# A change to a kernel

A Trainium2 kernel in raw Bass. Each change is traced through the code before it is run; then its result is given, and at the end why.

## The inputs

From the reference program:

~~~python
kernel_name = 'mk_adj_resnorm_d4_adj_r2_cb04d1'
~~~

The reference program's inputs, by name, type and shape:

~~~text
x: float32 [5000, 128]
adj: float32 [5000, 5000]
L0_gnn_h0: float32 [5000, 128]
L0_gnn_y: float32 [5000, 16]
L1_gnn_W1: float32 [64, 128]
L1_gnn_W2: float32 [64, 64]
L1_gnn_W3: float32 [64, 128]
L1_gnn_U1: float32 [2, 128, 128]
L1_gnn_U2: float32 [2, 128, 128]
L1_gnn_ln_g: float32 [128]
L1_gnn_ln_b: float32 [128]
L2_gnn_W: float32 [128, 128]
L2_gnn_a_l: float32 [4, 32]
L2_gnn_a_r: float32 [4, 32]
L2_gnn_bias: float32 [128]
L3_gnn_W: float32 [128, 128]
L3_gnn_a: float32 [256, 1]
L3_gnn_w_ih: float32 [384, 128]
L3_gnn_w_hh: float32 [384, 128]
L3_gnn_b_ih: float32 [384]
L3_gnn_b_hh: float32 [384]
~~~

## The kernel

This version passes the check below. Parts that the changes do not touch are left out, as marked.

~~~python
from contextlib import ExitStack
import concourse.bass as bass
from concourse import mybir
F32 = mybir.dt.float32
BF16 = mybir.dt.bfloat16
I32 = mybir.dt.int32
ALU = mybir.AluOpType
ACT = mybir.ActivationFunctionType
AX = mybir.AxisListType
N = 5000
F = 128
P = 125
NB = N // P
FA = F + 1
GC = 4
GW = GC * P
NG = NB // GC
PIECES = 5
PC = NB // PIECES
CLASSES = 16
ATT = 64
H = 4
D = F // H
DA = D + 1
# ... lines 25 to 30 left out
VW = NB * FA
VA, VB, VC, VD = 0, VW, 2 * VW, 3 * VW
XT = 4 * VW
KT = XT + N
EB = KT + N
RING = EB + 2 * N
SCR = RING + N
ARENA = SCR + N // 2
# ... lines 39 to 41 left out
HB = ERB + H * N
HALF = N // 2
STEPS = [2.0 ** (8.0 / 2 ** k) for k in range(8)]
WINDOW = 24
DEPTH = 3
SLACK = 1e-6
TINY = 1e-37
BISECTIONS = 3
# ... lines 50 to 57 stand in the diff
        ident = ctx.enter_context(nc.sbuf_tensor("ident", [128, 128], F32))
        wt = ctx.enter_context(nc.sbuf_tensor("wt", [128, 2300], F32))
        turned = ctx.enter_context(nc.sbuf_tensor("turned", [P, 2, GW], F32))
        cols = ctx.enter_context(nc.sbuf_tensor("cols", [128, 416], F32))
        icols = ctx.enter_context(nc.sbuf_tensor("icols", [128, 8], I32))
        pair = ctx.enter_context(nc.sbuf_tensor("pair", [128, 2 * NB * H], F32))
        chosen = ctx.enter_context(nc.sbuf_tensor("chosen", [128, DEPTH, ATT + 2], F32))
        row_ids = ctx.enter_context(nc.sbuf_tensor("row_ids", [128, 4], I32))
        ps = ctx.enter_context(nc.psum_tensor("ps", [128, 8, 512], F32))
        def rows(at, width, parts=P):
            return arena[0:parts, at:at + width]
        def nodes(at, width):
            return arena[0:P, at:at + NB * width].rearrange("p (b f) -> p b f", b=NB)
        def per_row(col, width=F):
            return col.broadcast_to([P, NB, width])
        def spread(row):
            return row.unsqueeze(1).broadcast_to([P, NB, F])
        def layer_norm(v, y, sq, stat, s_var, s_std, n):
            mean, var = stat[:, 0:NB], stat[:, NB:2 * NB]
# ... lines 77 to 80 left out
            v.tensor_tensor(y, y, per_row(mean), ALU.subtract)
# ... lines 82 to 93 left out
        ONES, TOTALS = wt[0:P, 1664:1664 + P], wt[0:P, 1800:1800 + F]
# ... lines 95 to 98 left out
        stat = cols[0:P, 0:2 * NB]
        recip = cols[0:P, 80:80 + NB * H]
        el = cols[0:P, 240:240 + NB * H]
        with nc.semaphore("s_zero") as s_zero, nc.semaphore("s_x") as s_x, nc.semaphore("s_id") as s_id, \
                nc.Block() as block:
            @block.gpsimd
            def _(g):
                g.memset(ident[:, :], 0.0).then_inc(s_zero, 1)
# ... lines 107 to 111 left out
            def _(sp):
                sp.dma_start(nodes(VA, FA)[:, :, 0:F], nat(x)).then_inc(s_x, 16)
                sp.dma_start(nodes(VC, FA)[:, :, 0:F], nat(h0)).then_inc(s_x, 16)
# ... lines 115 to 123 left out
                for k in range(4):
                    sp.dma_start(arena[32 * k:32 * k + CLASSES, XT:XT + N], yT).then_inc(s_x, 16)
# ... lines 126 to 131 left out
        with ExitStack() as c0:
            sem = lambda n: c0.enter_context(nc.semaphore("l0_" + n))
            SLOTS, QUAD = 5, 4
            PER = NB // QUAD
            QUADS = NG * PER
            QW = QUAD * GW
            loaded = [sem(f"loaded{q}") for q in range(SLOTS)]
            s_gram, s_weights, s_abs, s_added = sem("gram"), sem("weights"), sem("abs"), sem("added")
            s_agg, s_norm, s_agg_kept, s_norm_kept = sem("agg"), sem("norm"), sem("agg_kept"), sem("norm_kept")
            ring = rows(EB, SLOTS * QW, 128)
# ... lines 142 to 149 left out
            def _(sp):
                for q in range(QUADS):
# ... lines 152 to 155 left out
                    sp.dma_start(ring[:, (q % SLOTS) * QW:(q % SLOTS + 1) * QW],
                                 adj_wide[s * 128:(s + 1) * 128, i * QW:(i + 1) * QW])\
                      .then_inc(loaded[q % SLOTS], 16)
            @block.tensor
            def _(pe):
# ... lines 161 to 168 left out
                def aggregate(q):
# ... lines 170 to 173 left out
                    for k in range(QUAD):
                        c = i * QUAD + k
                        mm = pe.matmul(agg(s), nodes(VA, FA)[:, c, 0:F], quad(q)[:, k * GW:(k + 1) * GW],
                                       start=(c == 0), stop=(c == NB - 1))
                    mm.then_inc(s_agg, 1)
                def sum_weights(s):
# ... lines 180 to 182 left out
                    for c in range(GC):
                        for k in range(QUAD):
                            at = k * GW + c * P
                            mm = pe.matmul(norm(s)[:, c:c + 1], mag_sum(s)[:, at:at + P],
                                           nodes(VA, FA)[:, 0, F:FA], start=(k == 0), stop=(k == QUAD - 1))
                    mm.then_inc(s_norm, 1)
# ... lines 189 to 197 left out
            def _(v):
                def weights(q):
                    v.wait_ge(loaded[q % SLOTS], 16 * (q // SLOTS + 1))
# ... lines 201 to 221 left out
            def _(a):
                def keep(s):
                    a.wait_ge(s_agg, (s + 1) * PER)
                    a.activation(rows(KT + s * GW, GW, F), agg(s), ACT.Copy).then_inc(s_agg_kept, 1)
                    a.wait_ge(s_norm, s + 1)
                    a.activation(stat[:, s * GC:(s + 1) * GC], norm(s), ACT.Copy).then_inc(s_norm_kept, 1)
# ... lines 228 to 235 left out
        with nc.semaphore("l0_back") as s_back, nc.semaphore("l0_copied") as s_copied, nc.Block() as block:
            @block.tensor
            def _(pe):
                for g in range(NG):
                    if g >= 2:
                        pe.wait_ge(s_copied, g - 1)
                    for c in range(GC):
                        o = (g * GC + c) * P
                        mm = pe.transpose(ps[0:P, g % 2, c * F:(c + 1) * F], rows(KT + o, P, F), ident[:, :])
# ... lines 245 to 252 left out
        def finish_layer(name, prepare, scratch_at, target):
            with nc.semaphore(name + "_var") as s_var, nc.semaphore(name + "_std") as s_std, \
                    nc.semaphore(name + "_done") as s_done, nc.semaphore(name + "_out") as s_out, \
# ... lines 256 to 264 left out
                def _(a):
                    a.wait_ge(s_var, 1)
                    a.activation(stat[:, NB:2 * NB], stat[:, NB:2 * NB], ACT.Sqrt).then_inc(s_std, 1)
                @block.sync
                def _(sp):
                    sp.wait_ge(s_done, 1)
                    sp.dma_start(nat(x_saved), y).then_inc(s_out, 16)
                    sp.wait_ge(s_out, 16)
# ... lines 273 to 289 left out
        def transposed(src, width, dst):
            past = banks["used"]
            banks["used"] += NG
            with nc.Block() as block:
                @block.tensor
                def _(pe):
                    for g in range(NG):
                        if g >= 2:
                            pe.wait_ge(s_emptied, past + g - 1)
                        for c in range(GC):
                            mm = pe.transpose(ps[0:F, g % 2, c * P:(c + 1) * P],
                                              nodes(src, width)[:, g * GC + c, 0:F], ident[0:P, 0:P])
                        mm.then_inc(s_filled, 1)
                @block.scalar
                def _(a):
                    for g in range(NG):
                        a.wait_ge(s_filled, past + g + 1)
                        a.activation(rows(dst + g * GW, GW, F), ps[0:F, g % 2, 0:GW], ACT.Copy)\
                         .then_inc(s_emptied, 1)
        def keys_and_queries(name):
            with nc.semaphore(name + "_p") as s_p, nc.semaphore(name + "_v") as s_v, \
                    nc.semaphore(name + "_q") as s_q, nc.Block() as block:
# ... lines 312 to 325 left out
                def _(a):
                    for g in range(NG):
# ... lines 328 to 330 left out
                        a.activation(half_q, ps[0:ATT, 1, 0:GW], ACT.Copy).then_inc(s_v, 1)
                        a.wait_ge(s_q, g + 1)
                        a.activation(arena[ATT:2 * ATT, KT + g * GW:KT + (g + 1) * GW],
                                     ps[0:ATT, 2, 0:GW], ACT.Copy).then_inc(s_v, 1)
        own_queries = arena[0:P, EB:EB + NB * (ATT + 2)].rearrange("p (b f) -> p b f", b=NB)
        places = rows(SCR, NB).bitcast(I32)
        def keys_and_arranged_queries(name):
            with ExitStack() as c3:
                sem = lambda n: c3.enter_context(nc.semaphore(f"{name}_{n}"))
                s_first, s_key, s_half, s_second = sem("first"), sem("key"), sem("half"), sem("second")
                s_own, s_step, s_sum, s_ids, s_zero = sem("own"), sem("step"), sem("sum"), sem("ids"), sem("zero")
# ... lines 342 to 358 left out
                def _(pe):
                    for g in range(NG):
# ... lines 361 to 372 left out
                        for c in range(GC):
                            mm = pe.matmul(ps[0:P, 3 + g % 2, c * ATT:(c + 1) * ATT], half_q[:, c * P:(c + 1) * P],
                                           wt[0:ATT, 128:192], start=True, stop=True)
                        mm.then_inc(s_second, 1)
# ... lines 377 to 383 left out
                def _(a):
                    for g in range(NG):
                        a.wait_ge(s_first, 2 * g + 1)
                        a.activation(rows(KT + g * GW, GW, ATT), ps[0:ATT, g % 2, 0:GW], ACT.Copy).then_inc(s_key, 1)
# ... lines 388 to 390 left out
                        a.activation(half_q, ps[0:ATT, 2, 0:GW], ACT.Copy).then_inc(s_half, 1)
# ... lines 392 to 396 left out
                def _(v):
# ... lines 398 to 409 left out
                    v.tensor_copy(own_queries[:, :, ATT:ATT + 1], spot.unsqueeze(2))
                    v.wait_ge(s_sum, 1)
                    v.tensor_scalar(limit, ps[0:P, 5, 0:1], LIGHT / N, None, ALU.mult)
# ... lines 413 to 430 left out
                    v.drain()
                    v.tensor_tensor(behind, behind, spot, ALU.subtract)
                    v.drain()
                    v.tensor_tensor(behind, behind, light, ALU.mult)
                    v.drain()
                    v.tensor_tensor(spot, spot, behind, ALU.add)
# ... lines 437 to 456 stand in the diff
                CANDS = 8 * N // span
                cands = [wt[0:P, 1336:1336 + CANDS], pair[0:P, 0:CANDS], cols[0:P, 80:80 + CANDS]]
                neg_max = [cols[0:P, 400 + k:401 + k] for k in range(DEPTH)]
                total = [cols[0:P, 404 + k:405 + k] for k in range(DEPTH)]
                windows = wt[0:P, 1656:1656 + CANDS]
                flags = wt[0:P, 1976:1980]
                zeros = wt[0:P, 1980:1980 + WINDOW]
                merged, mergedT = wt[0:32, 2024:2056], wt[0:32, 2056:2088]
                vals = wt[0:P, 2100:2100 + WINDOW]
                sums = wt[0:P, 2124:2125 + WINDOW]
                limits = wt[0:P, 2150:2150 + WINDOW]
                counts = wt[0:P, 2174:2174 + WINDOW]
                needles = wt[0:P, 2198:2198 + WINDOW]
                small = wt[0:P, 2222:2282]
                scratch = rows(SCR, HALF)
                dump = rows(SCR, HALF).bitcast(BF16)
                rank, equal = (rows(at, HALF // 2).bitcast(mybir.dt.int16) for at in (SCR, SCR + HALF // 2))
# ... lines 474 to 491 stand in the diff
                            sp.wait_ge(s_placed, 16 * NB)
                        if b >= DEPTH:
                            sp.wait_ge(s_query_turned, b - DEPTH + 1)
# ... lines 495 to 509 stand in the diff
                        for b in range(NB):
                            gp.indirect_dma_start(out=q_saved, out_offset=bass.IndirectOffsetOnAxis(ap=places[:, b:b + 1], axis=0),
                                                  in_=own_queries[:, b, 0:ATT + 1], in_offset=None).then_inc(s_placed, 16)
                        def read_ids(b):
                            k = b % DEPTH
                            gp.wait_ge(chosen_in[k], 16 * (b // DEPTH + 1))
                            if b >= DEPTH:
                                gp.wait_ge(s_scattered, 16 * (b - DEPTH + 1))
                            gp.tensor_copy(row_ids[0:P, k:k + 1], chosen[0:P, k, ATT:ATT + 1]).then_inc(s_ids, 1)
                        def scatter(b):
                            k = b % DEPTH
                            gp.wait_ge(s_ids, b + 1)
                            gp.wait_ge(s_out, b + 2)
                            gp.indirect_dma_start(out=att_saved, out_offset=bass.IndirectOffsetOnAxis(ap=row_ids[0:P, k:k + 1], axis=0),
                                                  in_=nodes(raw_attend, FA)[:, b, :], in_offset=None).then_inc(s_scattered, 16)
                        read_ids(0)
                        read_ids(1)
                        for b in range(NB):
                            if b + 2 < NB:
                                read_ids(b + 2)
                            scatter(b)
# ... lines 531 to 630 stand in the diff
                                     accum_out=total[par]).then_inc(s_exp, 1)
                    def take(b):
                        for g in range(NG):
                            a.wait_ge(s_turn, b * NG + g + 1)
                            if g >= 2:
                                a.wait_ge(s_used, b * NG + g - 1)
# ... lines 637 to 676 stand in the diff
                    goal, cut, lo_hi, found, reach, base, gain = (
                        small[:, 0:1], small[:, 1:2], small[:, 2:4], small[:, 4:5], small[:, 5:6],
                        small[:, 6:7], small[:, 7:8])
                    lo, hi = small[:, 2:3], small[:, 3:4]
                    halves, mid, mass = small[:, 8:10], small[:, 10:11], small[:, 11:12]
# ... lines 682 to 686 left out
                    ordinal = small[:, 24:24 + WINDOW]
                    is_open = flags[0:P, 0:1].bitcast(I32)
                    verdicts, dropped_count, dropped = small[:, 48:54], small[:, 54:55], windows[:, 0:8 * rounds]
# ... lines 690 to 695 left out
                    for k in range(WINDOW):
# ... lines 697 to 699 left out
                    def maxima(b, par):
                        for g in range(NG):
                            v.wait_ge(s_copied, b * NG + g + 1 + NG)
                            v.sem_inc(s_begun, 1)
# ... lines 704 to 820 left out
                    def candidates_up_to_hi(w, cand):
                        for half in range(2):
# ... lines 823 to 826 left out
                            for c in range(HALF // span):
                                at = 8 * (half * HALF // span + c)
# ... lines 829 to 910 left out
                    def keep(par):
# ... lines 912 to 919 left out
                        with v.If(ties > 0):
                            at = 8 if rounds > 1 else 0
                            v.match_replace(w, needles[:, at:at + 8], w, 0.0)
# ... lines 923 to 925 left out
                    def step(b, u, ahead=True):
                        w, cand = work[u], cands[u]
                        if ahead:
                            maxima(b + 1, (u + 1) % DEPTH)
                        v.wait_ge(s_cand, b + 1)
                        v.wait_ge(s_exp, b + 1)
                        v.memset(gain, 0.0)
                        v.drain()
                        search(u)
                        first = worst()
                        with v.If(first > 2):
                            mass_above(cand, windows, hi, base)
                            with v.Fori(0, REFINE_ROUNDS[0]):
                                second = worst()
                                with v.If(second > 2):
                                    with v.Fori(0, REFINE_ROUNDS[1]):
                                        more = worst()
                                        with v.If(more > 2):
# ... lines 944 to 958 stand in the diff
                    for g in range(NG):
                        if g >= 2:
                            pe.wait_ge(s_a, g - 1)
# ... lines 962 to 971 stand in the diff
                    for g in range(NG):
                        v.wait_ge(s_m, g + 1)
                        hs = nodes(h_at, FA)[:, g * GC:(g + 1) * GC, 0:F]
                        v.tensor_tensor(hs, hs, ps[0:P, g % 2, :].rearrange("p (c f) -> p c f", c=GC),
                                        ALU.add).then_inc(s_a, 1)
# ... lines 977 to 981 left out
        def copy_stage(name, pairs):
            with nc.semaphore(name + "_c") as s_c, nc.Block() as block:
                @block.sync
                def _(sp):
                    for dst, src in pairs:
                        sp.dma_start(dst, src).then_inc(s_c, 16)
                    sp.wait_ge(s_c, 16 * len(pairs))
        def normalise(*ats):
            def body(v):
                for at in ats:
                    r = recip[:, 0:NB]
                    v.tensor_copy(r.unsqueeze(2), nodes(at, FA)[:, :, F:FA])
                    v.drain()
                    v.reciprocal(r, r)
                    v.drain()
                    t = nodes(at, FA)[:, :, 0:F]
                    v.tensor_tensor(t, t, per_row(r), ALU.mult)
                    v.memset(nodes(at, FA)[:, :, F:FA], 1.0)
                    v.drain()
            vector_stage(body)
# ... lines 1002 to 1021 stand in the diff
                    y = nodes(VB, FA)[:, :, 0:F]
                    layer_norm(v, y, nodes(VD, F), stat, s_var, s_std, 1)
                    v.tensor_tensor(y, y, spread(wt[0:P, 704:832]), ALU.mult)
                    v.drain()
                    v.tensor_tensor(y, y, spread(wt[0:P, 832:960]), ALU.add)
                    v.drain()
                @block.scalar
                def _(a):
                    a.wait_ge(s_var, 1)
                    a.activation(stat[:, NB:2 * NB], stat[:, NB:2 * NB], ACT.Sqrt).then_inc(s_std, 1)
            finish_layer("l1f", lambda v: (v.tensor_tensor(
                nodes(VA, FA)[:, :, 0:F], nodes(VB, FA)[:, :, 0:F], nodes(VC, FA)[:, :, 0:F], ALU.add),
                v.drain()), VD, VA)
        def shift_terms(name, heads, width, values):
            with nc.semaphore(name + "_v") as s_v, nc.semaphore(name + "_t") as s_t, \
                    nc.semaphore(name + "_e") as s_e, nc.Block() as block:
# ... lines 1038 to 1068 left out
                def _(pe):
                    pe.wait_ge(s_v, 1)
                    pe.transpose(ps[0:heads, 0, 0:P], per_head, ident[0:P, 0:P]).then_inc(s_t, 1)
# ... lines 1072 to 1079 left out
        def source_rows(name, heads, weights, hT, dst):
            with nc.semaphore(name + "_m") as s_m, nc.semaphore(name + "_e") as s_e, nc.Block() as block:
# ... lines 1082 to 1099 left out
        def attend_l2():
            with ExitStack() as c2:
                sem = lambda n: c2.enter_context(nc.semaphore(f"l2_{n}"))
                SLOTS, WSLOTS, PASS = 3, 6, 2 * GW
                PAIRS = NB // 2
                loaded = [sem(f"loaded{q}") for q in range(SLOTS)]
                s_looped, s_open, s_weight = sem("looped"), sem("open"), sem("weight")
                s_used, s_kept, s_back, s_out = sem("used"), sem("kept"), sem("back"), sem("out")
# ... lines 1108 to 1119 left out
                def _(sp):
                    for n in range(5 * PAIRS):
# ... lines 1122 to 1124 left out
                        for g in range(2):
                            sp.dma_start(slot(n)[:, g, :, :].rearrange("p c w -> p (c w)"),
                                         adj_wide[(2 * r + g) * 128:(2 * r + g + 1) * 128,
                                                  2 * k * GW:(2 * k + 2) * GW]).then_inc(loaded[n % SLOTS], 16)
                @block.gpsimd
                def _(gp):
                    for n in range(5 * PAIRS):
                        r, k = divmod(n, PAIRS)
                        for c in (2 * k, 2 * k + 1):
                            if c // 8 != r:
                                continue
                            at = (c % 4) * P
                            own = slot(n)[0:P, (c % 8) // 4, c % 2, at:at + P]
                            gp.wait_ge(loaded[n % SLOTS], 32 * (n // SLOTS + 1))
                            gp.tensor_tensor(own, own, ident[0:P, 0:P], ALU.add).then_inc(s_looped, 1)
                @block.scalar
                def _(a):
                    def open_entries(n):
                        a.wait_ge(loaded[n % SLOTS], 32 * (n // SLOTS + 1))
# ... lines 1144 to 1148 left out
                    def keep_pass(r):
                        for q in range(4):
                            a.wait_ge(s_used, 2 * (r * NB + NB - 1) + q % 2 + 1)
                            if r:
                                a.wait_ge(s_back, 4 * (r - 1) + q + 1)
                            a.activation(sums[:, q * GW:(q + 1) * GW], ps[:, q, 0:GW], ACT.Copy).then_inc(s_kept, 1)
                    def keep_nodes(r):
                        for q in range(4):
# ... lines 1157 to 1159 left out
                            a.activation(out_view[:, b:b + GC, 2 * pr:2 * pr + 2, :],
                                         ps[0:P, 4 + q, :].rearrange("p (c t f) -> p c t f", c=GC, t=2)[:, :, :, 0:DA],
                                         ACT.Copy).then_inc(s_out, 1)
# ... lines 1163 to 1172 left out
                def _(v):
                    for m in range(5 * NB * H):
# ... lines 1175 to 1178 left out
                        if m >= WSLOTS:
                            v.wait_ge(s_used, (m - WSLOTS) // 2 + 1)
# ... lines 1181 to 1186 left out
                def _(pe):
                    def weigh(r, c, pr):
                        m = (r * NB + c) * H + 2 * pr
                        pe.wait_ge(s_weight, m + 2)
                        for g in range(2):
# ... lines 1192 to 1194 left out
                            for t in range(2):
                                at = (c * H + 2 * pr + t) * DA
                                mm = pe.matmul(ps[64 * t:64 * t + 64, q, 0:GW], flat_v[:, at:at + 64],
                                               weight(m + t)[:, g * GW:(g + 1) * GW],
                                               start=(c == 0), stop=(c == NB - 1))
                        mm.then_inc(s_used, 1)
                    def turn_back(r):
                        for q in range(4):
                            pe.wait_ge(s_kept, 4 * r + q + 1)
                            if r:
                                pe.wait_ge(s_out, 4 * (r - 1) + q + 1)
                            for c in range(GC):
                                mm = pe.transpose(ps[0:P, 4 + q, c * 128:(c + 1) * 128],
# ... lines 1208 to 1216 left out
        def attend_l3(v_at, src_at, out_at):
            with ExitStack() as c2:
                sem = lambda n: c2.enter_context(nc.semaphore(f"l3_{n}"))
                SLOTS, WSLOTS = 6, 8
                PAIRS = NB // 2
                loaded = [sem(f"loaded{q}") for q in range(SLOTS)]
                s_open, s_weight, s_used, s_kept = sem("open"), sem("weight"), sem("used"), sem("kept")
# ... lines 1224 to 1263 left out
                def _(pe):
                    for m in range(NG * NB):
# ... lines 1266 to 1269 left out
                        for k in range(GC):
                            mm = pe.matmul(acc(g)[:, k, :], weight(m)[:, k * P:(k + 1) * P],
                                           nodes(v_at, FA)[:, c, :], start=(c == 0), stop=(c == NB - 1))
                        mm.then_inc(s_used, 1)
        def sum_of_values(name, v_at, dst):
            with nc.semaphore(name + "_z") as s_z, nc.semaphore(name + "_m") as s_m, nc.Block() as block:
# ... lines 1276 to 1279 left out
                def _(pe):
                    pe.wait_ge(s_z, 1)
                    for b in range(NB):
                        mm = pe.matmul(ps[0:P, 0, 0:F], ONES, nodes(v_at, FA)[:, b, 0:F],
# ... lines 1284 to 1306 left out
        def linear_stage(jobs):
            past = banks["used"]
            banks["used"] += len(jobs)
            with nc.Block() as block:
                @block.tensor
                def _(pe):
                    for n, (products, _) in enumerate(jobs):
                        if n >= 4:
                            pe.wait_ge(s_emptied, past + n - 3)
                        for bank_part, lhsT, rhs, start, stop in products:
                            mm = pe.matmul(bank_part(ps[:, n % 4, :]), lhsT, rhs, start=start, stop=stop)
# ... lines 1318 to 1330 left out
        if STOP >= 2:
# ... lines 1332 to 1334 left out
            with nc.semaphore("l2_w") as s_w, nc.semaphore("l2_s") as s_s, nc.semaphore("l2_d") as s_d, \
# ... lines 1336 to 1407 left out
            with nc.semaphore("l2_v") as s_v, nc.semaphore("l2_a") as s_a, nc.Block() as block:
# ... lines 1409 to 1455 left out
        if STOP >= 3:
# ... lines 1457 to 1459 left out
            with nc.semaphore("l3_w") as s_w, nc.Block() as block:
# ... lines 1461 to 1508 left out
            with nc.semaphore("l3_v") as s_v, nc.semaphore("l3_a") as s_a, nc.Block() as block:
# ... lines 1510 to 1539 left out
            finish_layer("l3f", lambda v: None, T3, VA)
        copy_stage("end", [(nat(out), nodes(VA, FA)[:, :, 0:F])])
STOP = 3
def kernel(**inputs):
# ... lines 1544 to 1549 left out
    tiles = adj.reshape(NB, P, NB, P).transpose(0, 3, 2, 1).reshape(N, N)
# ... lines 1551 to 1553 left out
    laid = {
        "x": x, "adj_tiles": tiles, "adj_wide": wide, "h0": h0, "yT": i["L0_gnn_y"][::-1].T,
# ... lines 1556 to 1558 left out
        "g2_wT": i["L2_gnn_W"].T, "a_l": i["L2_gnn_a_l"].reshape(1, -1), "a_r": i["L2_gnn_a_r"].reshape(1, -1),
        "bias2": i["L2_gnn_bias"].reshape(1, -1), "g3_w": i["L3_gnn_W"], "g3_a": i["L3_gnn_a"],
        "w_ihT": i["L3_gnn_w_ih"].T, "w_hhT": i["L3_gnn_w_hh"].T,
        "b_ih": i["L3_gnn_b_ih"].reshape(1, -1), "b_hh": i["L3_gnn_b_hh"].reshape(1, -1),
    }
    nc = _bacc.Bacc("TRN2", target_bir_lowering=False, num_devices=1)
    arrays, args = {}, []
    for name, a in laid.items():
# ... lines 1567 to 1574 stand in the diff
    gnn_kernel(nc, *args)
    return _run(nc, [arrays], core_ids=[0]).results[0]["out_dram"][::-1]
~~~

## The check

Each version is built for the chip and then run in the instruction-level simulator with its race detector on. The run must end, and the outputs must be finite and agree with the reference within bounds. A version can fail by a data race, a semaphore race, a deadlock, NaN or inf, wrong values, a read of memory that it has not written, or a refusal by the build. The simulator fills memory that was never written with NaN and refuses most reads of bytes that still belong to an earlier tile.

## Change 1, to the kernel above

~~~diff
--- before.py
+++ after.py
@@ -50,8 +50,9 @@
 CANDIDATE_BISECTIONS = 4
 REFINE_ROUNDS = (4, 3)
 LIGHT = 0.55
+SPREADS = (5, 3, [4] * 8 + [0, 3, 3] + [1, 1, 2, 1] * 6 + [2, 2, 0, 0, 0])
 def gnn_kernel(nc, x, adj_tiles, adj_wide, h0, yT, w1T, w2T, w3T, u1T, u2T, ln_g, ln_b,
-               g2_wT, a_l, a_r, bias2, g3_w, g3_a, w_ihT, w_hhT, b_ih, b_hh, x_saved, h_saved, q_saved, att_saved, out):
+               g2_wT, a_l, a_r, bias2, g3_w, g3_a, w_ihT, w_hhT, b_ih, b_hh, x_saved, q_saved, att_saved, out):
     nat = lambda d: d.rearrange("(b p) f -> p b f", p=P)
     with ExitStack() as ctx:
         arena = ctx.enter_context(nc.sbuf_tensor("arena", [128, ARENA], F32))
@@ -437,20 +438,25 @@
                     v.drain()
                     v.tensor_copy(places, spot)
                     v.drain()
-        def attention_step(name, v_diffuse, v_attend, raw_diffuse, raw_attend, steps, rounds, span, lead, arranged):
+        def attention_step(name, v_attend, raw_attend, steps, rounds, span, spreads=(), arranged=False):
             with ExitStack() as c1:
                 sem = lambda n: c1.enter_context(nc.semaphore(f"{name}_{n}"))
-                loaded = [sem(f"loaded{q}") for q in range(PIECES)]
                 s_query, s_logit, s_copied = sem("query"), sem("logit"), sem("copied")
                 s_max, s_exp, s_kept = sem("max"), sem("exp"), sem("kept")
                 s_cand, s_begun = sem("cand"), sem("begun")
-                s_turn, s_taken, s_used = sem("turn"), sem("taken"), sem("used")
-                s_spread, s_out = sem("spread"), sem("out")
-                s_diffused, s_diff_kept = sem("diffused"), sem("diff_kept")
+                s_turn, s_taken, s_used, s_out = sem("turn"), sem("taken"), sem("used"), sem("out")
                 if arranged:
                     s_query_turned, s_ids = sem("query_turned"), sem("ids")
                     s_placed, s_scattered = sem("placed"), sem("scattered")
                     chosen_in = [sem(f"chosen_in{k}") for k in range(DEPTH)]
+                if spreads:
+                    loaded = [sem(f"loaded{q}") for q in range(PIECES)]
+                    s_spread, s_diffused, s_diff_kept = sem("spread"), sem("diffused"), sem("diff_kept")
+                    s_scaled = sem("scaled")
+                    ahead_of_logits, ahead_of_blocks, per_block = spreads
+                    first_in = [ahead_of_logits + ahead_of_blocks + sum(per_block[:b]) for b in range(NB + 1)]
+                    in_block = lambda b: range(first_in[b], first_in[b + 1])
+                    scaled_at = next(b for b in range(NB) if first_in[b] >= NB) + 1
                 ring = rows(RING, N)
                 work = [rows(EB, N), rows(EB + N, N), rows(XT, N)]
                 query = [wt[0:ATT, at:at + P] for at in (960, 1085, 1210)]
@@ -474,18 +480,20 @@
                 banks_turn = ps[0:P, 0:2, 0:GW]
                 bank_logit = [ps[0:P, k, 0:GW] for k in (2, 3, 6, 7)]
                 freed = [NG - 2, NG - 1, NG - 4, NG - 3] + [g - 4 for g in range(4, NG)]
-                acc_attend, acc_diffuse = ps[0:P, 4, 0:FA], ps[0:P, 5, 0:FA]
-                LOOPS = (NB - 1 - max(2, lead)) // DEPTH
+                acc_attend = ps[0:P, 4, 0:FA]
+                acc_spread = lambda n: ps[0:P, 5, 256 * (n % 2):256 * (n % 2) + FA]
                 query_turned = ps[0:ATT, 4, 2 * P:3 * P]
+                spread_from, spread_to = (VA, VC), (VC, VA)
                 block = c1.enter_context(nc.Block())
                 @block.sync
                 def _(sp):
-                    def adjacency(b):
+                    def adjacency(n):
+                        r = n % NB
                         for q in range(PIECES):
-                            if b:
-                                sp.wait_ge(s_spread, (b - 1) * PIECES + q + 1)
+                            if n:
+                                sp.wait_ge(s_spread, (n - 1) * PIECES + q + 1)
                             sp.dma_start(ring[:, q * 1000:(q + 1) * 1000],
-                                         adj_tiles[b * P:(b + 1) * P, q * 1000:(q + 1) * 1000])\
+                                         adj_tiles[r * P:(r + 1) * P, q * 1000:(q + 1) * 1000])\
                               .then_inc(loaded[q], 16)
                     def chosen_rows(b):
                         if b == 0:
@@ -495,15 +503,21 @@
                             sp.wait_ge(s_ids, b - DEPTH + 1)
                         sp.dma_start(chosen[0:P, b % DEPTH, 0:ATT + 1], q_saved[b * P:(b + 1) * P, :])\
                           .then_inc(chosen_in[b % DEPTH], 16)
-                    for b in range(lead):
-                        adjacency(b)
+                    if spreads:
+                        for n in range(ahead_of_logits):
+                            adjacency(n)
+                    if arranged:
+                        for b in range(DEPTH):
+                            chosen_rows(b)
+                    if spreads:
+                        for n in range(ahead_of_logits, first_in[0]):
+                            adjacency(n)
                     for b in range(NB):
-                        if arranged:
-                            chosen_rows(b)
-                        if b >= DEPTH and b - DEPTH + lead < NB:
-                            adjacency(b - DEPTH + lead)
-                    for b in range(NB - DEPTH + lead, NB):
-                        adjacency(b)
+                        if arranged and b + DEPTH < NB:
+                            chosen_rows(b + DEPTH)
+                        if spreads:
+                            for n in in_block(b):
+                                adjacency(n)
                 if arranged:
                     @block.gpsimd
                     def _(gp):
@@ -531,100 +545,98 @@
                         gp.wait_ge(s_scattered, 16 * NB)
                 @block.tensor
                 def _(pe):
-                    def logits(b, par):
+                    def logits(b):
                         pe.wait_ge(s_query, b + 1)
                         for g in range(NG):
                             pe.wait_ge(s_copied, (b if g >= 4 else b - 1) * NG + freed[g] + 1 + NG)
-                            pe.matmul(bank_logit[g % 4], query[par], rows(KT + g * GW, GW, ATT),
+                            pe.matmul(bank_logit[g % 4], query[b % DEPTH], rows(KT + g * GW, GW, ATT),
                                       start=True, stop=True).then_inc(s_logit, 1)
-                    def turn(b, par, g):
+                    def turn(b, g):
                         pe.wait_ge(s_taken, b * NG + g + 1)
                         for c in range(GC):
                             j = (g * GC + c) * P
                             mm = pe.transpose(banks_turn[:, g % 2, c * P:(c + 1) * P],
-                                              work[par][:, j:j + P], ident[0:P, 0:P])
+                                              work[b % DEPTH][:, j:j + P], ident[0:P, 0:P])
                         mm.then_inc(s_turn, 1)
-                    def multiply(b, par, g):
+                    def multiply(b, g):
                         pe.wait_ge(s_taken, b * NG + g + 3)
                         for c in range(GC):
                             j = g * GC + c
                             mm = pe.matmul(acc_attend, turned[:, g % 2, c * P:(c + 1) * P],
                                            nodes(v_attend, FA)[:, j, :], start=(j == 0), stop=(j == NB - 1))
                         mm.then_inc(s_used, 1)
-                    def attend(b, par):
+                    def attend(b):
                         pe.wait_ge(s_kept, b + 1)
                         pe.wait_ge(s_out, b + 1)
-                        turn(b, par, 0)
+                        turn(b, 0)
                         for g in range(NG):
                             if g + 1 < NG:
-                                turn(b, par, g + 1)
-                            multiply(b, par, g)
-                    def diffuse(b):
-                        if not isinstance(b, int) or b > 0:
-                            pe.wait_ge(s_diff_kept, b)
+                                turn(b, g + 1)
+                            multiply(b, g)
+                    def diffuse(n):
+                        r = n % NB
+                        values = nodes(spread_from[n // NB], FA)
+                        if n == NB:
+                            pe.wait_ge(s_scaled, 1)
+                        if n >= 2:
+                            pe.wait_ge(s_diff_kept, n - 1)
                         for q in range(PIECES):
-                            pe.wait_ge(loaded[q], 16 * b + 16)
+                            pe.wait_ge(loaded[q], 16 * n + 16)
                             for c in range(PC):
                                 j = q * PC + c
-                                mm = pe.matmul(acc_diffuse, ring[:, j * P:(j + 1) * P],
-                                               nodes(v_diffuse, FA)[:, j, :], start=(j == 0), stop=False)
+                                mm = pe.matmul(acc_spread(n), ring[:, j * P:(j + 1) * P], values[:, j, :],
+                                               start=(j == 0), stop=False)
                             mm.then_inc(s_spread, 1)
-                        pe.matmul(acc_diffuse, ident[0:P, 0:P],
-                                  nodes(v_diffuse, FA)[:, bass.ds(b, 1), :].rearrange("p o f -> p (o f)"),
+                        pe.matmul(acc_spread(n), ident[0:P, 0:P], values[:, r, :],
                                   start=False, stop=True).then_inc(s_diffused, 1)
-                    def turn_query(b, k, n):
-                        pe.wait_ge(chosen_in[k], 16 * n + 16)
-                        if not isinstance(b, int) or b >= 3:
+                    def turn_query(b):
+                        pe.wait_ge(chosen_in[b % DEPTH], 16 * (b // DEPTH) + 16)
+                        if b >= 3:
                             pe.wait_ge(s_out, b - 2)
-                        if not isinstance(b, int) or b >= 1:
+                        if b >= 1:
                             pe.wait_ge(s_query, b)
-                        pe.sem_inc(s_begun, 1)
-                        pe.transpose(query_turned, chosen[0:P, k, 0:ATT], ident[0:P, 0:P]).then_inc(s_query_turned, 1)
-                    def step(b, u, n):
-                        looped = not isinstance(b, int)
-                        if arranged and (looped or b + 2 < NB):
-                            turn_query(b + 2, (u + 2) % DEPTH, n)
-                        if looped or b > 0:
-                            attend(b - 1, (u - 1) % DEPTH)
-                        if looped or b + 2 < NB:
-                            logits(b + 2, (u + 2) % DEPTH)
-                        if looped or b + lead < NB:
-                            diffuse(b + lead)
-                    if arranged:
-                        for b in range(lead):
-                            diffuse(b)
+                        pe.transpose(query_turned, chosen[0:P, b % DEPTH, 0:ATT], ident[0:P, 0:P])\
+                          .then_inc(s_query_turned, 1)
+                    if spreads:
+                        for n in range(ahead_of_logits):
+                            diffuse(n)
                     for b in range(2):
                         if arranged:
-                            turn_query(b, b, 0)
-                        logits(b, b)
-                    if not arranged:
-                        for b in range(lead):
-                            diffuse(b)
-                    step(0, 0, 0)
-                    with pe.Fori(0, LOOPS) as k:
-                        for u in range(DEPTH):
-                            step(k * DEPTH + u + 1, (u + 1) % DEPTH, k + 1)
-                    for b in range(LOOPS * DEPTH + 1, NB):
-                        step(b, b % DEPTH, (b + 2) // DEPTH)
-                    attend(NB - 1, (NB - 1) % DEPTH)
+                            turn_query(b)
+                        logits(b)
+                    if spreads:
+                        for n in range(ahead_of_logits, first_in[0]):
+                            diffuse(n)
+                    for b in range(NB):
+                        if arranged and b + 2 < NB:
+                            turn_query(b + 2)
+                        if b > 0:
+                            attend(b - 1)
+                        if b + 2 < NB:
+                            logits(b + 2)
+                        if spreads:
+                            for n in in_block(b):
+                                diffuse(n)
+                    attend(NB - 1)
                 @block.scalar
                 def _(a):
                     a.sem_inc(s_copied, NG)
                     a.sem_inc(s_taken, 2)
                     a.sem_inc(s_out, 1)
-                    def set_query(b, par):
+                    def set_query(b):
                         if arranged:
                             a.wait_ge(s_query_turned, b + 1)
-                            a.activation(query[par], query_turned, ACT.Copy).then_inc(s_query, 1)
+                            a.activation(query[b % DEPTH], query_turned, ACT.Copy).then_inc(s_query, 1)
                         else:
-                            a.activation(query[par], arena[ATT:2 * ATT, bass.ds(KT + b * P, P)], ACT.Copy)\
+                            a.activation(query[b % DEPTH], arena[ATT:2 * ATT, KT + b * P:KT + (b + 1) * P], ACT.Copy)\
                              .then_inc(s_query, 1)
-                    def copy_logits(b, par):
+                    def copy_logits(b):
                         for g in range(NG):
                             a.wait_ge(s_logit, b * NG + g + 1)
-                            a.activation(work[par][:, g * GW:(g + 1) * GW], bank_logit[g % 4],
+                            a.activation(work[b % DEPTH][:, g * GW:(g + 1) * GW], bank_logit[g % 4],
                                          ACT.Copy).then_inc(s_copied, 1)
-                    def exponentials(b, par):
+                    def exponentials(b):
+                        par = b % DEPTH
                         a.wait_ge(s_max, b + 1)
                         a.activation(cands[par], cands[par], ACT.Exp, bias=neg_max[par]).then_inc(s_cand, 1)
                         a.activation(work[par], work[par], ACT.Exp, bias=neg_max[par],
@@ -637,40 +649,35 @@
                             a.activation(turned[:, g % 2, :], banks_turn[:, g % 2, :], ACT.Copy)\
                              .then_inc(s_taken, 1)
                         a.wait_ge(s_used, (b + 1) * NG)
-                        a.activation(nodes(raw_attend, FA)[:, bass.ds(b, 1), :], acc_attend.unsqueeze(1),
+                        a.activation(nodes(raw_attend, FA)[:, b:b + 1, :], acc_attend.unsqueeze(1),
                                      ACT.Copy).then_inc(s_out, 1)
-                    def keep_diffused(b):
-                        a.wait_ge(s_diffused, b + 1)
-                        a.activation(nodes(raw_diffuse, FA)[:, bass.ds(b, 1), :], acc_diffuse.unsqueeze(1),
+                    def keep_diffused(n):
+                        a.wait_ge(s_diffused, n + 1)
+                        r = n % NB
+                        a.activation(nodes(spread_to[n // NB], FA)[:, r:r + 1, :], acc_spread(n).unsqueeze(1),
                                      ACT.Copy).then_inc(s_diff_kept, 1)
-                    def step(b, u):
-                        looped = not isinstance(b, int)
-                        if looped or b + 2 < NB:
-                            set_query(b + 2, (u + 2) % DEPTH)
-                        if looped or b > 0:
+                    if spreads:
+                        for n in range(ahead_of_logits):
+                            keep_diffused(n)
+                    for b in range(2):
+                        set_query(b)
+                        copy_logits(b)
+                    exponentials(0)
+                    if spreads:
+                        for n in range(ahead_of_logits, first_in[0]):
+                            keep_diffused(n)
+                    for b in range(NB):
+                        if b + 2 < NB:
+                            set_query(b + 2)
+                        if b > 0:
                             take(b - 1)
-                        if looped or b + 2 < NB:
-                            copy_logits(b + 2, (u + 2) % DEPTH)
-                        if looped or b + 1 < NB:
-                            exponentials(b + 1, (u + 1) % DEPTH)
-                        if looped or b + lead < NB:
-                            keep_diffused(b + lead)
-                    if arranged:
-                        for b in range(lead):
-                            keep_diffused(b)
-                    for b in range(2):
-                        set_query(b, b)
-                        copy_logits(b, b)
-                    exponentials(0, 0)
-                    if not arranged:
-                        for b in range(lead):
-                            keep_diffused(b)
-                    step(0, 0)
-                    with a.Fori(0, LOOPS) as k:
-                        for u in range(DEPTH):
-                            step(k * DEPTH + u + 1, (u + 1) % DEPTH)
-                    for b in range(LOOPS * DEPTH + 1, NB):
-                        step(b, b % DEPTH)
+                        if b + 2 < NB:
+                            copy_logits(b + 2)
+                        if b + 1 < NB:
+                            exponentials(b + 1)
+                        if spreads:
+                            for n in in_block(b):
+                                keep_diffused(n)
                     take(NB - 1)
                 @block.vector
                 def _(v):
@@ -944,15 +951,30 @@
                                             refine(w, cand)
                         keep(u)
                         v.drain().then_inc(s_kept, 1)
+                    def scale_spread():
+                        raw, degree = nodes(VC, FA), stat[:, 0:NB]
+                        v.wait_ge(s_diff_kept, NB)
+                        v.tensor_copy(degree.unsqueeze(2), raw[:, :, F:FA])
+                        v.drain()
+                        v.reciprocal(degree, degree)
+                        v.drain()
+                        v.tensor_tensor(raw[:, :, 0:F], raw[:, :, 0:F], per_row(degree), ALU.mult)
+                        v.memset(raw[:, :, F:FA], 1.0)
+                        v.drain().then_inc(s_scaled, 1)
                     ROUND = 4 * DEPTH
-                    ROUNDS = (NB - 1) // ROUND
+                    straight = ROUND if spreads else 0
+                    ROUNDS = (NB - 1 - straight) // ROUND
                     maxima(0, 0)
+                    for b in range(straight):
+                        if b == scaled_at:
+                            scale_spread()
+                        step(b, b % DEPTH)
                     with v.Fori(0, ROUNDS) as k:
                         for u in range(ROUND):
-                            step(k * ROUND + u, u % DEPTH)
-                    for b in range(ROUNDS * ROUND, NB):
+                            step(k * ROUND + (u + straight), u % DEPTH)
+                    for b in range(straight + ROUNDS * ROUND, NB):
                         step(b, b % DEPTH, ahead=b + 1 < NB)
-        def mix_in(name, n, att_at, diff_at, h_at):
+        def mix_in(name, h_at, terms):
             with nc.semaphore(name + "_m") as s_m, nc.semaphore(name + "_a") as s_a, nc.Block() as block:
                 @block.tensor
                 def _(pe):
@@ -962,10 +984,9 @@
                         for c in range(GC):
                             o = (g * GC + c) * P
                             z = ps[0:P, g % 2, c * F:(c + 1) * F]
-                            pe.matmul(z, rows(diff_at + o, P, F), wt[0:F, 192 + n * F:192 + (n + 1) * F],
-                                      start=True, stop=False)
-                            mm = pe.matmul(z, rows(att_at + o, P, F), wt[0:F, 448 + n * F:448 + (n + 1) * F],
-                                           start=False, stop=True)
+                            for n, (at, weights) in enumerate(terms):
+                                mm = pe.matmul(z, rows(at + o, P, F), wt[0:F, weights:weights + F],
+                                               start=(n == 0), stop=(n == len(terms) - 1))
                         mm.then_inc(s_m, 1)
                 @block.vector
                 def _(v):
@@ -1002,20 +1023,19 @@
         if STOP >= 1:
             transposed(VA, FA, XT)
             keys_and_queries("l1q0")
-            attention_step("s0", VA, VA, VB, VC, STEPS[0:6], 1, 2 * P, 3, False)
-            normalise(VB, VC)
-            transposed(VB, FA, KT)
-            transposed(VC, FA, XT)
-            mix_in("l1m0", 0, XT, KT, VA)
-            copy_stage("l1h", [(nat(h_saved), nodes(VA, FA)[:, :, 0:F])])
+            attention_step("s0", VA, VB, STEPS[0:6], 1, 2 * P)
+            normalise(VB)
+            transposed(VB, FA, XT)
             keys_and_arranged_queries("l1q1")
-            attention_step("s1", VB, VC, VD, VA, STEPS[0:7], WINDOW // 8, P, 8, True)
-            copy_stage("l1o", [(nodes(VA, FA), att_saved.rearrange("(b p) f -> p b f", p=P))])
+            attention_step("s1", VB, VD, STEPS[0:7], WINDOW // 8, P, SPREADS, True)
+            copy_stage("l1o", [(nodes(VD, FA), att_saved.rearrange("(b p) f -> p b f", p=P))])
             normalise(VD, VA)
-            transposed(VD, FA, KT)
-            transposed(VA, FA, XT)
-            copy_stage("l1b", [(nodes(VB, FA)[:, :, 0:F], nat(h_saved)), (nodes(VC, FA)[:, :, 0:F], nat(x_saved))])
-            mix_in("l1m1", 1, XT, KT, VB)
+            transposed(VC, FA, KT)
+            transposed(VB, FA, XT)
+            transposed(VA, FA, EB)
+            transposed(VD, FA, EB + N)
+            copy_stage("l1b", [(nodes(VB, FA)[:, :, 0:F], nat(x_saved)), (nodes(VC, FA)[:, :, 0:F], nat(x_saved))])
+            mix_in("l1m", VB, [(KT, 192), (XT, 448), (EB, 192 + F), (EB + N, 448 + F)])
             with nc.semaphore("l1_var") as s_var, nc.semaphore("l1_std") as s_std, nc.Block() as block:
                 @block.vector
                 def _(v):
@@ -1567,8 +1587,7 @@
         a = _np.ascontiguousarray(a)
         arrays["in_" + name] = a
         args.append(nc.dram_tensor("in_" + name, a.shape, _mybir.dt.from_np(a.dtype), kind="ExternalInput").ap())
-    for name in ("x_saved", "h_saved"):
-        args.append(nc.dram_tensor(name, (N, F), F32, kind="Internal").ap())
+    args.append(nc.dram_tensor("x_saved", (N, F), F32, kind="Internal").ap())
     args.append(nc.dram_tensor("q_saved", (N, ATT + 1), F32, kind="Internal").ap())
     args.append(nc.dram_tensor("att_saved", (N, FA), F32, kind="Internal").ap())
     args.append(nc.dram_tensor("out_dram", (N, F), F32, kind="ExternalOutput").ap())
~~~

### Trace

1. The diff by hunk.
- Constants: `SPREADS` is added; the `h_saved` argument and DRAM tensor go.
- `attention_step`: new signature. `s_spread`, `s_diffused`, `s_diff_kept`, `s_scaled` and `loaded` exist only with spreads.
- PSUM: `acc_diffuse` at bank 5 becomes `acc_spread(n)`, bank 5 columns 0:129 or 256:385.
- Sync: `adjacency(n)` runs over 80 spreads; `chosen_rows` is issued up to three blocks early.
- Tensor: loops are unrolled, `diffuse(n)` gets a new wait, and `sem_inc(s_begun)` leaves `turn_query`.
- Scalar: loops are unrolled; `keep_diffused(n)` writes VC, then VA.
- Vector: `scale_spread` is added, with 12 straight steps.
- `mix_in` takes four terms. The layer 1 sequence uses VA, VB, VC, VD, KT, XT and EB differently.

2. Schedule numbers. `per_block` has 8+3+24+5 = 40 entries and sums to 32+6+30+4 = 72. With 5+3 ahead that makes 80 = 2·NB. `first_in[0]` is 8 and `first_in[8]` is 40, so `scaled_at` is 9. `in_block(7)` is 36..39, `in_block(8)` is empty, `in_block(9)` is 40..42. `first_in[40]` is 80, so n // NB stays at 0 or 1 and the pairs `(VA, VC)`, `(VC, VA)` are never over-indexed.

3. Adjacency ring. `adjacency(n)` waits `s_spread >= (n-1)*PIECES + q + 1`, which is the last read of piece q by spread n-1. For n=1, q=0 that is 1; for n=79, q=4 it is 395. `diffuse` waits `loaded[q] >= 16*n + 16`: 16, 32, ..., 1280. Each piece has one DMA in flight, since the next waits for the matmul that waited on the previous one. The ring is ordered. `r = n % NB` repeats the tiles for the second pass.

4. Does the early query loading stall? Sync issues adjacency 0..4, chosen 0..2, adjacency 5..7, then chosen b+3 per block. `chosen_rows(b+3)` needs `s_query_turned >= b+1`, and `turn_query(b)` occurs in Tensor block b-2. `s_ids >= b+1` comes from the Pool queue's `read_ids(b)`, whose input is already issued. For b=0 the turn precedes block 0. Nothing there waits on a later adjacency load, so no cycle forms.

5. Does scaling stall? Vector reaches `scale_spread` after `step(8)`, which has already issued `maxima(9)`. It waits `s_diff_kept >= 40`. Scalar gives the fortieth in its block 7, after `exponentials(8)`, which needs `maxima(8)` from step 7. Tensor's `diffuse(39)` is in block 7 after `attend(6)`. All of these precede step 9. Tensor then waits `s_scaled` in block 9, after `attend(8)`, fed by step 8. The chain goes forward only.

6. Values of the two passes. Pass one reads VA and Scalar writes VC. Scaling multiplies 0:F by the reciprocal of column F and memsets that column to 1.0, with a drain carrying `s_scaled`. Pass two reads VC and writes VA; all pass-one reads of VA precede `s_diff_kept` 40. `degree` uses `cols` 0:40, while `cands[2]` uses 80:400 and `neg_max` starts at 400, so those do not overlap. `stat` users inside the left-out search lines cannot be seen.

7. Does column 129 or a start flag damage an open group? Spread n starts in the other half of bank 5 and `start=True` clears the bank's written bits. Spread n-1 has by then had its `stop=True` identity matmul, and Tensor matmuls complete in program order. No partial sum is lost.

8. Who separates Scalar's read of bank 5 from the next spread? `diffuse(n)` now has `if n >= 2: pe.wait_ge(s_diff_kept, n - 1)`. For n=1 there is no such wait. For n=2 the wait is for 1, the read of spread 0. So while Scalar executes `keep_diffused(0)` on `acc_spread(0)`, columns 0:129 of bank 5, Tensor may run `diffuse(1)` into columns 256:385 of the same bank. Both cover partitions 0..124.

9. Could another semaphore close it? `diffuse(1)` waits only on `loaded[q] >= 32`. Those loads wait on `s_spread` 1..5, raised by Tensor's own matmuls, the last before the identity matmul that raises `s_diffused`. None comes from Scalar's read. Piece 0 may load long before spread 0 ends, so Tensor can go on at once while Scalar starts on `s_diffused`. For n=40, `s_scaled` orders it; for n=41 the wait is for 40 and spread 40's read is again open. The removed code had `wait_ge(s_diff_kept, b)`, so no such window existed.

10. Is a disjoint column range enough? The Trainium skill's PSUM page states that two engines on one bank and quadrant collide even at disjoint columns, reads included, and that the hardware does not stall for it. The kernel treats bank 4 that way: `turn_query` waits `s_out` b-2, although `query_turned` (250:375) and `acc_attend` (0:129) do not overlap in bytes. That wait remains; bank 5 has no counterpart.

11. Bank 4 after the change. `turn_query(b+2)` waits for the read of attend(b-2) through `s_out >= b`. Attend's multiplies wait `s_taken` values that Scalar raises only after `set_query(b+2)`. That bank stays separated.

12. Query and logit slots. `work[(b+2)%3]` equals `work[(b-1)%3]`; Scalar's `take(b-1)` precedes `copy_logits(b+2)`. The Vector loop is 12 straight steps, 2 rounds of 12, then 36..39, covering all 40.

13. Layer 1 sequence. VC, VB, VA and VD go to KT, XT, EB and EB+N after attention is over; EB+2N is RING, so they fit. The terms pair with weights 192, 448, 192+F, 448+F, as the two old mixes did. VB is reloaded from `x_saved` as h, which holds if VA equalled `x_saved`. The writer of VA in `finish_layer` and any scratch of `keys_and_arranged_queries` are left out.

14. Weighing. Schedule counts, scaling and buffers close. Bank 5 does not: from spread 1 on, a Tensor write and a Scalar read of one bank and the same quadrants are unordered. It would be met first, before any value comparison. The doubt is whether the detector judges by bank or only by bytes; by bytes the halves are disjoint and the version would pass. The forecast is a PSUM bank conflict.

Verdict before the run: it fails with a data race (chance of passing: 42 in 100).

### Result

The version failed with a data race.

~~~text
PsumBankConflict: PSUM bank conflict (core 0): Activation READ(ps) and the earlier PE WRITE(ps) both use PSUM bank 5, partitions 0-31, and nothing orders them: the earlier instruction is PE instruction #4824 and engine Activation is only synchronized with PE instructions through #4814.
Prior Instruction I-18800 :  PE Matmult out=[dt.float32@ps_set+2816:[[4096, 125], [1, 129]]] in=[dt.float32@arena_set+1161:[[48140, 125], [1, 129]], dt.float32@arena_set+41765:[[48140, 125], [1, 125]]] start_tensor_calc=False stop_tensor_calc=False tile_size=(128, 128) tile_position=(0, 0) 
Current Instruction I-27584 : ACT Activation wait:S[s1_diffused]>=1 out=[dt.float32@arena_set+10320:[[48140, 125], [1, 129]]] in=[dt.float32@ps_set+2560:[[4096, 125], [1, 129]], 0, 1, 0] func=ActivationFunctionType.Copy  update:S[s1_diff_kept]++1
~~~

## Trying a fix

Step 8 found it: PE #4824 writes spread 1 at ps+2816 while Activation, synchronized through PE #4814, reads spread 0 at ps+2560, both in bank 5. `if n >= 2` with `n - 1` is the faulty wait. Every spread must await its predecessor's read; the other banks are occupied.

~~~diff
--- before.py
+++ after.py
@@ -579,6 +579,6 @@
                         if n == NB:
                             pe.wait_ge(s_scaled, 1)
-                        if n >= 2:
-                            pe.wait_ge(s_diff_kept, n - 1)
+                        if n >= 1:
+                            pe.wait_ge(s_diff_kept, n)
                         for q in range(PIECES):
                             pe.wait_ge(loaded[q], 16 * n + 16)
~~~

Each spread now starts after Scalar has read the previous one, and `s_diffused` orders the reverse direction, so bank 5 has one user at a time. Tensor may wait for `exponentials(b+1)`, but that needs only `maxima(b+1)` and earlier steps, so no cycle appears; the fortieth read still precedes `s_scaled`. The remaining risk is a fault in later, left-out search or layer code that the early stop hid. A pass is likelier. Chance of passing: 83 in 100.

The patched version passed the check.

The pass confirms the new wait cures the conflict; the patched version was not run on a chip. Scalar's read of one spread can no longer overlap the next spread's matmuls, an overlap the bank rule forbids anyway. At n=40 the wait adds nothing, since `s_scaled` already follows the fortieth read. The halves in `acc_spread` remain but now serve no purpose; one region at columns 0:129 would do.

## Why change 1 failed

The rule that decides is bank plus quadrant, not bytes: TensorE's write and ScalarE's read of one PSUM bank in the same quadrants need an order between them even at disjoint columns. The Trainium skill's PSUM page states it. Before the change, `pe.wait_ge(s_diff_kept, b)` supplied that order for each trip after the first.

A chip would be harmed if the accesses overlap in time: that page reports a collision error and mostly wrong read data. The failing version was not run on a chip.

The trace in hindsight. Step 8 decided it, with step 9 ruling out every other order for spread 1 and step 10 supplying the bank rule. The schedule counts of step 2 and the last ring wait of 395 in step 3 hold on a recount. Step 9's second window, spread 41 against the read of spread 40, follows from the same lines but is not named by the message; the wait for 41 closes it in the patched version. The result settles step 14's doubt: the detector judges by bank, although the halves share no byte. Step 14's "from spread 1 on" is too wide. Spread 5 and the first spread of each block were already ordered, because the `logits` or `attend` before them waits for Scalar signals given after the preceding `keep_diffused`; the window was open for the other spreads after spread 0. Step 13 rested on left-out lines for the writer of `VA`, and step 6 for other users of `stat`; the patched version keeps both and gives values within bounds in the simulator.

To carry over. When a change double-buffers an accumulator inside one PSUM bank and relaxes the wait by one trip, check whether another engine's read of one half can meet TensorE's write of the other. Disjoint columns of the same bank and quadrant do not make that overlap legal.
